# A change to a kernel

A Trainium2 kernel in raw Bass. Each change is traced through the code before it is run; then its result is given, and at the end why.

## The inputs

From the reference program:

~~~python
kernel_name = 'mk_adaln_d1_jaxref_r8_69dcf3'
~~~

The reference program's inputs, by name, type and shape:

~~~text
L0_attn_x: float32 [8, 512, 128]
L0_attn_Wq: float32 [128, 128]
L0_attn_Wk: float32 [128, 128]
L0_attn_Wv: float32 [128, 128]
L0_attn_Wo: float32 [128, 128]
L0_attn_Wg1: float32 [128, 8]
L0_attn_Wg2: float32 [8, 128]
L0_attn_ln_w: float32 [128]
L0_attn_ln_b: float32 [128]
L0_ffn_ln1_w: float32 [128]
L0_ffn_ln1_b: float32 [128]
L0_ffn_w_qkv: float32 [128, 384]
L0_ffn_w_proj: float32 [128, 128]
L0_ffn_ln2_w: float32 [128]
L0_ffn_ln2_b: float32 [128]
L0_ffn_gate_w: float32 [128, 8]
L0_ffn_gate_b: float32 [8]
L0_ffn_w1: float32 [8, 128, 512]
L0_ffn_w2: float32 [8, 512, 128]
L0_c: float32 [8, 128]
L0_wmod: float32 [128, 768]
~~~

## The kernel

This version passes the check below. Parts that the changes do not touch are left out, as marked.

~~~python
from contextlib import ExitStack
import numpy as np
import concourse.bass as bass
from concourse import mybir
F32 = mybir.dt.float32
F32R = mybir.dt.float32r
U32 = mybir.dt.uint32
ALU = mybir.AluOpType
ACT = mybir.ActivationFunctionType
AX = mybir.AxisListType.X
P = 128
HEADS = 16
HD = P // HEADS
E = 8
# ... lines 15 to 30 left out
LN_X_AT, T_X_AT, QKV_AT, GATE_AT, ROPE_AT, T_QK_AT = 58, 65, (67, 68, 69, 70), 72, 74, 80
END = 1000
UNITS = 19
class Stage:
    def __init__(self, steps):
        self.steps, self.at = steps, 0
    def go_on(self, slot):
        while self.at <= slot:
            self.at = next(self.steps, END)
def is_row(row, n):
    return isinstance(row, int) and row == n
EPS = 1e-5
HG = 4
HJ = HEADS // HG
QR = 32
TILES = 32
REGION = (TILES + 1) * P
SLOT_TILES = TILES + E
RING = 8
Z, RESIDUAL, GATE, TOKEN = slice(0, P), slice(P, 2 * P), slice(2 * P, 3 * P), slice(3 * P, 3 * P + 1)
SLOT = 3 * P + 1
# ... lines 52 to 89 left out
def build(nc, a, out, scratch, slots):
    B, S, D = a["x"].shape
# ... lines 92 to 97 left out
    with ExitStack() as ctx:
        def sb(name, shape, dt=F32):
            return ctx.enter_context(nc.sbuf_tensor(name, shape, dt))
        def sem(name):
            return ctx.enter_context(nc.semaphore(name))
        table = sb("table", [P, TABLE_COLS])
        def const(name):
            s, n = TABLE[name]
            return table[:, s:s + n]
        ident = const("ident")
        attn_w = sb("attn_w", [P, 4 * P])
        attn_wo = sb("attn_wo", [P, P])
        msa_w = sb("msa_w", [P, 3 * P])
        rep_w = sb("rep_w", [P, 2, HG, HJ, 4, HD])
# ... lines 112 to 115 left out
        minus_half = sb("minus_half", [P, NT])
# ... lines 117 to 121 left out
        ident_r = sb("ident_r", [P, P], F32R)
# ... lines 123 to 138 left out
        rows = sb("rows", [P, NT, SLOT])
# ... lines 140 to 143 left out
        v_heads = sb("v_heads", [P, NT, HG, HJ * (QR + HD)])
        qT = sb("qT", [P, S])
        kT = sb("kT", [P, S])
        exps = sb("exps", [P, EXP_RING, HJ, S])
# ... lines 148 to 151 left out
        q_blocks = sb("q_blocks", [P, 2, HEADS, P])
        spare = q_blocks[:, :, :, :].rearrange("p c h n -> p (c h n)")
        scores_m = sb("scores_m", [P, 2, 4, 4, P])
        state = sb("state", [P, 3, P])
        gate1_wT, gate2_w = (spare[0:HD, n * P:(n + 1) * P] for n in (12, 13))
        mod, modt = (spare[0:B, n * 6 * P:(n + 1) * 6 * P] for n in range(2))
        x1 = sb("x1", [P, NT, P])
        vones = sb("vones", [P, NT, HEADS, QR])
        rounded = sb("rounded", [P, 2, S], F32R)
        kq_parts = sb("kq_parts", [P, 2 * HG, S], F32R)
        q_quads = sb("q_quads", [P, HG, HJ, S], F32R)
        negmax = sb("negmax", [P, HG, HJ, NT])
        shift = sb("shift", [P, HG, NT, HJ, 2], F32R)
        shiftT = sb("shiftT", [2 * HJ, 2, S], F32R)
        yT = sb("yT", [P, HG, S])
# ... lines 167 to 171 left out
        cum = sb("cum", [P, NT + 1, E])
# ... lines 173 to 177 left out
        def take(*shape, dt=F32):
            n = int(np.prod(shape))
            part = after_scores[:, used[0]:used[0] + n]
            used[0] += n
            assert used[0] <= HEADS * P
            if dt != F32:
                part = part.bitcast(dt)
            return part if len(shape) == 1 else part.rearrange(
# ... lines 186 to 199 left out
        pads_at = sb("pads_at", [P, E], U32)
        zT = vones[:, :, :, :].rearrange("p a b c -> p (a b c)")[:, 0:2 * P].rearrange("p (a b) -> p a b", b=P)
        y_tile = x
# ... lines 203 to 214 stand in the diff
        mod_ready = sem("mod_ready")
        mod_stored = sem("mod_stored")
# ... lines 217 to 222 stand in the diff
        pool_step = sem("pool_step")
        h_ready = sem("h_ready")
        transposed = sem("transposed")
# ... lines 226 to 236 left out
        qT_ready = sem("qT_ready")
        kT_ready = sem("kT_ready")
        blocks_ready = sem("blocks_ready")
        unit_mm = sem("unit_mm")
# ... lines 241 to 263 left out
        y_transposed = sem("y_transposed")
# ... lines 265 to 281 left out
        dve_step = sem("dve_step")
        cum_ready = sem("cum_ready")
        route_step = sem("route_step")
# ... lines 285 to 290 stand in the diff
        z_mm = sem("z_mm")
        zT_done = sem("zT_done")
        w1_copied = sem("w1_copied")
        up_mm = sem("up_mm")
        gelu_done = sem("gelu_done")
        down_mm = sem("down_mm")
        y_scaled = sem("y_scaled")
        y_done = sem("y_done")
# ... lines 299 to 305 stand in the diff
            return 6 + r % 2 if r < KEYS_67 else 5
        def max_tile(i, following, s):
            if i is not None and s < NQ:
# ... lines 309 to 315 left out
        def _(sp):
            def load(dst, src):
                sp.dma_start(dst, src).then_inc(loaded, 16)
            sp.dma_start(cT[:, :], a["cT"]).then_inc(c_loaded, 16)
            sp.dma_start(wmod, a["wmod"]).then_inc(c_loaded, 16)
            def load_x(row):
                sp.dma_start(x[:, :, :], a["x"][bass.ds(row, 1)].rearrange("a (t p) d -> p (a t) d", p=P))\
                    .then_inc(x_landed, 16)
            def mod_rows(row, first, count):
                return scratch[bass.ds(row, 1), first * P:(first + count) * P]
# ... lines 326 to 333 stand in the diff
            load_x(0)
            load(table[:, :], a["table"])
            load(gate1_wT[:, :], a["Wg1T"])
            load(gate2_w[:, :], a["Wg2"])
            load(attn_w[:, 0:P], a["Wq"])
            load(attn_w[:, P:2 * P], a["Wk"])
            load(attn_w[:, 2 * P:3 * P], a["Wv"])
            load(msa_w[:, :], a["w_qkv"])
            load(ln_cols[:, :], a["ln_cols"])
            load(attn_wo[:, :], a["Wo"])
            load(proj_w[:, :], a["w_proj"])
# ... lines 345 to 350 stand in the diff
                sp.wait_ge(x1_ready, row)
# ... lines 352 to 357 stand in the diff
                    if g == 2 and has_before:
                        sp.wait_ge(scattered, 16 * NT * i)
                        load_gb(i)
                    if g == 2 and has_inputs:
                        next_x(i + 2)
                    if g == 3 and has_inputs:
                        next_mod(i + 2)
                    sp.wait_ge(shiftT_ready, i * HG + g + 1)
                    for j in range(HJ):
                        r = QR * j + 3 * HD
                        sp.dma_start(q_quads[r:r + 2, g, j, :].bitcast(F32),
                                     shiftT[2 * j:2 * j + 2, g % 2, :].bitcast(F32)).then_inc(shift_landed[g % 2], 16)
# ... lines 370 to 373 left out
            softmax_row(0, False, True)
            with sp.Fori(1, B - 2) as i:
                softmax_row(i, True, True)
            softmax_row(B - 2, True, False)
            softmax_row(B - 1, True, False)
            sp.wait_ge(yT_ready, HG * B)
            sp.dma_start(w1, a["w1"].rearrange("e p n -> p e n")).then_inc(w_loaded, 16)
            sp.dma_start(w2, a["w2"].rearrange("e (t p) n -> p e t n", p=P)).then_inc(w_loaded, 16)
# ... lines 382 to 392 stand in the diff
                sp.dma_start(z_in[:, r, :], slots[bass.ds(at, P), :]).then_inc(z_landed[r], 16)
            for r in range(RING):
                load_z(r, r)
            with sp.Fori(1, SLOT_TILES // RING) as k:
                for r in range(RING):
                    sp.wait_ge(out_stored[r], 16 * k)
                    load_z(k * RING + r, r)
            for r in range(RING):
# ... lines 401 to 407 stand in the diff
            def pause(k, n):
                pool.wait_ge(paused[k], n + 1)
                nc.gpsimd.tensor_tensor(pauses[:, k:k + 1], minus_half[:, 0:1], minus_half[:, 1:2], ALU.mult)                    .then_inc(paused[k], 1)
            def rsqrt(ready, done, count):
                pool.wait_ge(ready, count)
                nc.gpsimd.tensor_tensor(rstd[:, :], vareps[:, :], minus_half[:, :], ALU.pow).then_inc(done, 1)
            def query_blocks(row, c):
                if c < 2:
                    pool.wait_ge(qT_ready, row + 1)
                else:
                    pool.wait_ge(unit_mm, row * UNITS + 5 * (c - 1))
                nc.gpsimd.tensor_tensor(q_blocks[:, c % 2], qT[:, c * P:(c + 1) * P].unsqueeze(1)
                                        .broadcast_to([P, HEADS, P]),
                                        const("head_mask").unsqueeze(2).broadcast_to([P, HEADS, P]), ALU.mult)\
# ... lines 422 to 428 stand in the diff
                                        mod_bc[:, CB - GA, :].unsqueeze(1).broadcast_to([P, NT, P]), ALU.mult)\
                    .then_inc(pool_step, 1)
                pool.wait_ge(pool_step, row + 1)
                nc.gpsimd.tensor_tensor(h[:, :, :], h[:, :, :],
                                        mod_bc[:, SB - GA, :].unsqueeze(1).broadcast_to([P, NT, P]), ALU.add)\
                    .then_inc(h_ready, 1)
            def query_quads(row, g):
                pool.wait_ge(parts_ready, row * 2 * HG + 2 * g + 2)
                nc.gpsimd.tensor_tensor(q_quads[:, g], kq_parts[:, 2 * g + 1, :].bitcast(F32).unsqueeze(1)
                                        .broadcast_to([P, HJ, S]),
                                        const("quad_mask").unsqueeze(2).broadcast_to([P, HJ, S]), ALU.mult)\
                    .then_inc(quads_ready, 1)
            def cross(row):
                heads = silu_qk[:, :, :].rearrange("p t (h d) -> p t h d", d=HD)
                crosses = tanh_qk[:, :, :].rearrange("p t (h d) -> p t h d", d=HD)
                sin = const("sin").rearrange("p (t d) -> p t d", d=HD).unsqueeze(2)
                hd2 = HD // 2
                pool.wait_ge(silu_ready, row * NT + NT)
                for d0, d1 in ((0, hd2), (hd2, 0)):
                    nc.gpsimd.tensor_tensor(crosses[:, :, :, d0:d0 + hd2], heads[:, :, :, d1:d1 + hd2],
                                            sin[:, :, :, d0:d0 + hd2].broadcast_to([P, NT, 2 * HEADS, hd2]), ALU.mult)\
# ... lines 450 to 458 left out
            def scatter(row):
# ... lines 460 to 462 left out
                for t in range(NT):
                    pool.indirect_dma_start(slots, bass.IndirectOffsetOnAxis(ap=slot[:, t:t + 1], axis=0),
                                            rows[:, t, :], None).then_inc(scattered, 16)
            def softmax_row(before, after, ahead):
                if after is not None:
                    query_blocks(after, 3)
                if before is not None:
                    rsqrt(var2_ready, rstd2_ready, before + 1)
                if before is not None:
                    finish(before)
                if after is not None:
                    rsqrt(var_ready, rstd_ready, after * LNS + LN_ATTN + 1)
                if before is not None:
                    scatter(before)
                if after is not None:
                    rsqrt(var_ready, rstd_ready, after * LNS + LN_X1 + 1)
                    modulate(after)
                    rsqrt(var_ready, rstd_ready, after * LNS + LN_H + 1)
                if ahead is not None:
                    rsqrt(var_ready, rstd_ready, ahead * LNS + LN_X + 1)
                if after is not None:
                    query_quads(after, 0)
                    query_quads(after, 1)
                if ahead is not None:
                    cross(ahead)
                if after is not None:
                    query_quads(after, 2)
                if ahead is not None:
                    for c in range(3):
                        query_blocks(ahead, c)
                if after is not None:
                    query_quads(after, 3)
# ... lines 495 to 500 stand in the diff
            softmax_row(None, 1, 2)
            with pool.Fori(1, B - 2) as i:
# ... lines 503 to 513 stand in the diff
                pool.indirect_dma_start(out_rows, bass.IndirectOffsetOnAxis(ap=z_in[:, r, TOKEN].bitcast(U32), axis=0),
                                        y_tile[:, r % 4, :], None, bounds_check=B * S - 1, oob_is_err=False)\
                    .then_inc(out_stored[r], 16)
            with pool.Fori(0, SLOT_TILES // RING) as k:
                for r in range(RING):
                    scatter_out(k * RING + r, r)
        @block.scalar
        def _(act):
            act.wait_ge(c_loaded, 32)
            nc.scalar.activation(cth[:, :], cT[:, :], ACT.Tanh, scale=0.5).then_inc(silu_c, 1)
            act.wait_ge(loaded, 16 * N_LOADS)
            def copy_T(row, n, dst, b, w, bias):
# ... lines 526 to 533 stand in the diff
                    act.wait_ge(qkv_mm, row * NT + t + 1)
                    nc.scalar.activation(tanh_qk[:, t, :], bank[:, t % 2, 0:2 * P], ACT.Tanh, scale=0.5)
                    nc.scalar.activation(v[:, t, :], bank[:, t % 2, 2 * P:3 * P], ACT.Identity)
                    nc.scalar.activation(v_heads[:, t].rearrange("p q (j n) -> p q j n", j=HJ)[:, :, :, 0:HD], bank[:, t % 2, 2 * P:3 * P].rearrange(
                        "p (q j d) -> p q j d", q=HG, d=HD), ACT.Identity).then_inc(tanh_ready, 1)
                yield GATE_AT + 1
                act.wait_ge(gate_mm, row + 1)
                nc.scalar.activation(tanh_gateT[:, :], bank[:, 0, :], ACT.Tanh, scale=0.5).then_inc(gate_ready, 1)
                yield T_QK_AT + 1
                act.wait_ge(q_transposed, row + 1)
                nc.scalar.activation(qT[:, :], bank[:, 0, :], ACT.Identity).then_inc(qT_ready, 1)
                yield T_QK_AT + 2
                act.wait_ge(k_transposed, row + 1)
                nc.scalar.activation(kT[:, :], bank[:, 1, :], ACT.Identity).then_inc(kT_ready, 1)
# ... lines 548 to 552 left out
            def keys(row):
                for r in range(2 * HG):
# ... lines 555 to 558 left out
                    sel = const(("k_sel", "q_sel")[r % 2])
                    nc.scalar.activation(rounded[:, r % 2, :], bank[:, key_bank(r), :], ACT.Identity,
                                         scale=sel[:, 0:1], bias=sel[:, 2:3]).then_inc(rounded_ready, 1)
            def values(row):
                yield VALUES_AT + 1
                act.wait_ge(vproj_mm, row + 1)
                nc.scalar.activation(vones[:, :, :, 0:HD],
                                     bank[:, 4, :].rearrange("p (t h d) -> p t h d", h=HEADS, d=HD),
# ... lines 567 to 582 left out
            def softmax_row(i, *stages):
                stages = [Stage(steps) for steps in stages]
                for s in range(HEAD, SLOTS):
                    for stage in stages:
                        stage.go_on(s)
                    if i is None:
                        continue
                    if s % 16 == SHIFT % 16 and SHIFT <= s < SHIFT + 16 * HG:
                        g = (s - SHIFT) // 16
                        act.wait_ge(shift_mm, i * HG + g + 1)
                        if g >= 2:
                            act.wait_ge(shift_landed[g % 2], i * 16 * HJ * 2 + 16 * HJ)
                        nc.scalar.activation(shiftT[:, g % 2, :], bank[0:2 * HJ, 5, :], ACT.Identity)\
                            .then_inc(shiftT_ready, 1)
                    m = s - LAG_S2
                    if 0 <= m < NQ:
                        w, j = divmod(m, HJ)
                        act.wait_ge(s2_mm, i * NQ + m + 1)
                        if j == 0 and w >= EXP_RING:
                            act.wait_ge(pv_mm, i * HG * NT + w + 1 - EXP_RING)
                        nc.scalar.activation(exps[:, w % EXP_RING, j, :], bank[:, 2 + m % 2, :], ACT.Exp, scale=SCALE)\
                            .then_inc(exp_ready, 1)
                    if m >= 27 and m % 16 == 11:
                        g = (m - 27) // 16
                        act.wait_ge(pv_mm, i * HG * NT + NT * (g + 1))
                        nc.scalar.activation(yT[:, g, :], bank[:, 4, :], ACT.Identity).then_inc(yT_ready, 1)
                for stage in stages:
                    stage.go_on(END - 1)
            softmax_row(None, inputs(0))
            softmax_row(None, linear(0), inputs(1), keys(0))
            softmax_row(0, values(0), carry(0, False), linear(1), inputs(2), keys(1))
            with act.Fori(1, B - 2) as i:
                softmax_row(i, finish(i - 1), values(i), carry(i, True), linear(i + 1), inputs(i + 2), keys(i + 1))
# ... lines 616 to 621 stand in the diff
                                     bias=ln_cols[:, 5:6]).then_inc(zT_done, 1)
            def activate(n, r):
                act.wait_ge(up_mm, n + 1)
# ... lines 625 to 627 left out
            with act.Fori(0, SLOT_TILES // RING - 1) as k:
                for r in range(RING):
                    copy_z(k * RING + r + 1, r + 1)
                    activate(k * RING + r, r)
            for n in range(SLOT_TILES - RING, SLOT_TILES):
# ... lines 633 to 636 left out
        def _(pe):
            mm = nc.tensor.matmul
            pe.wait_ge(silu_c, 2)
            mm(bank[0:B, 0, :], cth[:, :], wmod[:, 0:S], start=True, stop=True)
            for n in range(2):
                mm(bank[:, 3, n * B:(n + 1) * B], wmod[:, n * P:(n + 1) * P], cth[:, :], start=True, stop=True)
# ... lines 643 to 649 stand in the diff
                for t in range(NT):
                    last = nc.tensor.transpose(tile(bank[:, b, :], t), src(t), ident)
                last.then_inc(signal, 1)
            def unit(row, c, n):
                u = 5 * c + (n if c < NT - 1 or n == 0 else n - 1)
                if u >= 2:
                    pe.wait_ge(unit_taken, row * UNITS + u - 1)
                elif not is_row(row, 0):
# ... lines 658 to 666 left out
                last.then_inc(unit_mm, 1)
            def attend(row, c, core):
                if c >= 1:
                    pe.wait_ge(gated, row * NT + c)
                elif not is_row(row, 0):
# ... lines 672 to 676 left out
                pe.wait_ge(unit_taken, row * UNITS + min(5 * (c + 1), UNITS))
# ... lines 678 to 680 left out
                for n in range(4):
                    for q in range(HG):
                        last = mm(bank[QR * q:QR * (q + 1), 5, 0:P], v_heads[:, c, q, QR * n:QR * (n + 1)],
# ... lines 684 to 691 left out
            def inputs(row, core):
                yield T_X_AT
                pe.wait_ge(norm_ready, row * LNS + LN_X + 1)
                if core is not None:
                    pe.wait_ge(max_taken, core * NQ + NQ)
                elif row:
                    pe.wait_ge(kT_ready, row)
                transpose_tiles(0, lambda t: norm[:, t, :], transposed)
                for t in range(NT):
                    yield QKV_AT[t]
                    if t == 0:
                        pe.wait_ge(hT_ready, row * 3 + 1)
                    if t >= 2:
                        pe.wait_ge(silu_ready, row * NT + t - 1)
# ... lines 706 to 711 stand in the diff
                pe.wait_ge(rot_ready, row + 1)
                pe.wait_ge(gate_ready, row + 1)
                transpose_tiles(0, lambda t: rot[:, t, 0:P], q_transposed)
                yield T_QK_AT + 1
                transpose_tiles(1, lambda t: rot[:, t, P:2 * P], k_transposed)
                steps = sorted([(CHUNK_AT[c] + UNIT_AT[n], c, n) for c in range(2) for n in range(5)] +
                               [(ATTEND_AT[0], 0, None)], key=lambda step: step[:2])
                for at, c, n in steps:
                    yield at
                    if n is None:
                        attend(row, 0, None)
                    else:
                        if c == n == 0:
                            pe.wait_ge(kT_ready, row + 1)
                        unit(row, c, n)
# ... lines 727 to 746 left out
            def keys(row):
                for r in range(2 * HG):
# ... lines 749 to 753 left out
                    if r == KEYS_67:
                        if is_row(row, 0):
# ... lines 756 to 758 left out
                    mm(bank[:, key_bank(r), :], rep_w[:, 1 - r % 2, r // 2].rearrange("p j c d -> p (j c d)"),
                       hT[:, :], start=True, stop=True).then_inc(qkproj_mm, 1)
            def values(row, has_before):
# ... lines 762 to 765 left out
                for t in range(NT):
                    last = mm(tile(bank[:, 4, :], t), tile(hT, t), msa_w[:, 2 * P:3 * P], start=True, stop=True)
                last.then_inc(vproj_mm, 1)
            def transpose_y(row, g, b):
                pe.wait_ge(yT_ready, row * HG + g + 1)
                for t in range(NT):
                    last = nc.tensor.transpose(tile(bank[:, b, :], t), tile(yT[:, g], t), ident)
                last.then_inc(y_transposed, 1)
# ... lines 774 to 780 left out
            def finish(row, has_next):
# ... lines 782 to 805 left out
                mm(bank[:, 4, 2 * P:2 * P + NT * E], const("ones"), flat, start=True, stop=True).then_inc(counted, 1)
# ... lines 807 to 832 left out
            def shifted_scores(i, m):
                g, t, j = m // (NT * HJ), m // HJ % NT, m % HJ
                if m % 16 == 0:
                    pe.wait_ge(shift_landed[g % 2], i * 16 * HJ * 2 + 16 * HJ * (g // 2 + 1))
# ... lines 837 to 840 left out
            def weighted_values(i, n, has_before):
                w, j = divmod(n, HJ)
                g, t = divmod(w, NT)
                if j == 0:
                    pe.wait_ge(exp_ready, i * NQ + n + HJ)
# ... lines 846 to 855 left out
            def softmax_row(i, following, has_before, has_next, has_ahead, *stages):
                stages = [Stage(steps) for steps in stages]
                for s in range(HEAD, SLOTS):
                    row, a = max_tile(i, following, s)
                    if row is not None:
                        max_scores(row, a, has_ahead)
                    for stage in stages:
                        stage.go_on(s)
                    if i is None:
                        continue
                    if s % 16 == SHIFT % 16 and SHIFT <= s < SHIFT + 16 * HG:
                        shift_rows(i, (s - SHIFT) // 16, has_next)
                    if 0 <= s - LAG_S2 < NQ:
                        shifted_scores(i, s - LAG_S2)
                    if 0 <= s - LAG_S2 - LAG_PV:
                        weighted_values(i, s - LAG_S2 - LAG_PV, has_before)
                for stage in stages:
                    stage.go_on(END - 1)
            softmax_row(None, None, False, False, False, inputs(0, None))
            softmax_row(None, 0, False, True, True, linear(0, None), inputs(1, None), keys(0))
            softmax_row(0, 1, False, True, True, values(0, False), linear(1, 0), outputs(0), inputs(2, 0), keys(1))
            with pe.Fori(1, B - 2) as i:
                softmax_row(i, i + 1, True, True, True, finish(i - 1, True), values(i, True), linear(i + 1, i),
                            outputs(i), inputs(i + 2, i), keys(i + 1))
            softmax_row(B - 2, B - 1, True, True, False, finish(B - 3, True), values(B - 2, True),
                        linear(B - 1, B - 2), outputs(B - 2), keys(B - 1))
            softmax_row(B - 1, None, True, False, False, finish(B - 2, True), values(B - 1, True), outputs(B - 1))
            softmax_row(None, None, True, False, False, finish(B - 1, False))
            def transpose_z(k, r):
                k, r = k + r // RING, r % RING
                pe.wait_ge(z_landed[r], 16 * (k + 1))
                nc.tensor.transpose(bank[:, r % 2, 0:P], z_in[:, r, Z], ident).then_inc(z_mm, 1)
            def expert_of(n):
                return pe.value_load(expert[0:1, bass.ds(n, 1)], min_val=0, max_val=E - 1)
# ... lines 890 to 898 left out
            def down(n, r, is_first):
# ... lines 900 to 903 left out
                for t in range(HT):
                    last = mm(bank[:, 6 + r % 2, 0:P], tile(geluT[:, r % 2], t),
                              w2[:, bass.ds(e, 1), t, :].rearrange("p a n -> p (a n)"),
# ... lines 907 to 911 left out
            for n in range(RING):
# ... lines 913 to 916 left out
            with pe.Fori(1, SLOT_TILES // RING - 1) as k:
                for r in range(RING):
                    transpose_z(k, r + 1)
                    up(k * RING + r, r, False)
                    down(k * RING + r - 1, r - 1, False)
            for n in range(SLOT_TILES - RING, SLOT_TILES + 1):
# ... lines 923 to 927 left out
        @block.vector
        def _(dve):
# ... lines 930 to 940 stand in the diff
            dve.wait_ge(mod_step, 2)
            for n, m in enumerate((1, 4)):
# ... lines 943 to 956 left out
            V.tensor_scalar(all_mod_cols[:, :, 0], bank[:, 3, 0:B], 0.5, None, ALU.mult).then_inc(mod_step, 1)
            V.tensor_scalar(all_mod_cols[:, :, 1], bank[:, 3, B:2 * B], 0.5, 1.0, ALU.mult, ALU.add)\
# ... lines 959 to 974 stand in the diff
                instruction.then_inc(dve_step, 1)
            def settle():
                dve.wait_ge(dve_step, steps[0] + steps[1])
            def variances(at, src, eps, signal):
                for t in range(NT):
                    if t == 2:
                        yield at + 1
                    step(V.bn_stats(stats[:, t, :], src[:, t, :]))
                yield at + 2
# ... lines 984 to 995 left out
            def normalize(at, src, rstd_signal, count, signal, dst=norm):
                dve.wait_ge(rstd_signal, count)
                for t in range(NT):
                    if t == 2:
                        yield at + 1
                    last = V.tensor_scalar(dst[:, t, 0:P], src[:, t, :], moments[:, 0, t:t + 1], rstd[:, t:t + 1],
                                           ALU.subtract, ALU.mult)
                last.then_inc(signal, 1)
            def layer_norm(row, n, src, eps, free, count):
                at = (LN_X_AT, LN_ATTN_AT, LN_X1_AT, LN_H_AT)[n]
                yield from variances(at, src, eps, var_ready)
                at += LN_SLOTS
                yield at
                if free is not None:
                    dve.wait_ge(free, count)
                yield from normalize(at, src, rstd_ready, row * LNS + n + 1, norm_ready)
            def tiles(b):
                return bank[:, b, :].rearrange("p (t n) -> p t n", n=P)
            def take_unit(row, c, n):
                u = 5 * c + (n if c < NT - 1 or n == 0 else n - 1)
                dve.wait_ge(unit_mm, row * UNITS + u + 1)
                if n == 1:
                    V.tensor_tensor(state[:, c, :], bank[:, 6 + u % 2, 0:P], const("blockdiag"), ALU.mult)\
                        .then_inc(unit_taken, 1)
                    if c >= 1:
                        dve.wait_ge(unit_taken, row * UNITS + u + 1)
# ... lines 1022 to 1026 left out
                V.tensor_tensor(scores_m[:, c % 2, max(n - 1, 0)],
                                bank[:, 6 + u % 2, :].rearrange("p (h n) -> p h n", n=P),
                                const("causal").unsqueeze(1).broadcast_to([P, 4, P]), ALU.mult)\
# ... lines 1030 to 1035 left out
            def gate(row, c):
# ... lines 1037 to 1039 left out
                at = slice(c * P, (c + 1) * P)
                V.scalar_tensor_tensor(attnT[:, at], tanh_gateT[:, at], 1.0, bank[:, 5, 0:P], ALU.add, ALU.mult)\
                    .then_inc(gated, 1)
            def inputs(row):
                yield LN_X_AT
                dve.wait_ge(x_landed, 16 * row + 16)
                yield from layer_norm(row, LN_X, x, EPS, *((None, 0) if is_row(row, 0) else (transposed, 3 * row)))
                for t in range(NT):
                    yield QKV_AT[t] + 2
                    dve.wait_ge(tanh_ready, row * NT + t + 1)
                    V.scalar_tensor_tensor(silu_qk[:, t, :], tanh_qk[:, t, :], 1.0, bank[:, t % 2, 0:2 * P],
                                           ALU.add, ALU.mult).then_inc(silu_ready, 1)
                yield ROPE_AT
                dve.wait_ge(silu_ready, row * NT + NT)
                step(V.tensor_tensor(rot[:, :, :].rearrange("p t (h d) -> p t h d", d=HD),
                                     silu_qk[:, :, :].rearrange("p t (h d) -> p t h d", d=HD),
                                     const("cos").rearrange("p (t d) -> p t d", d=HD).unsqueeze(2)
                                     .broadcast_to([P, NT, 2 * HEADS, HD]), ALU.mult))
                yield ROPE_AT + 4
                settle()
                dve.wait_ge(crossed, 2 * row + 2)
                V.tensor_tensor(rot[:, :, :], rot[:, :, :], tanh_qk[:, :, :], ALU.add).then_inc(rot_ready, 1)
                steps = sorted([(CHUNK_AT[c] + UNIT_AT[n] + 1, c, n) for c in range(2) for n in range(5)] +
                               [(ATTEND_AT[0] + 1, 0, None)], key=lambda step: step[:2])
                for at, c, n in steps:
                    yield at
                    if n is None:
                        gate(row, 0)
                    else:
                        take_unit(row, c, n)
            def linear(row):
# ... lines 1071 to 1074 left out
                    gate(row, c)
                yield LN_ATTN_AT
                dve.wait_ge(attn_transposed, row + 1)
# ... lines 1078 to 1084 stand in the diff
                if not is_row(row, 0):
                    dve.wait_ge(carried, 2 * row)
                V.tensor_tensor(x1[:, :, :], x1_gated, x[:, :, :], ALU.add).then_inc(x1_ready, 1)
# ... lines 1088 to 1093 left out
            def keys(row, core):
                for r in range(2 * HG):
# ... lines 1096 to 1099 left out
                    V.scalar_tensor_tensor(kq_parts[:, r, :], bank[:, key_bank(r), :],
                                           const(("k_sel", "q_sel")[r % 2])[:, 1:2],
                                           rounded[:, r % 2, :].bitcast(F32), ALU.mult, ALU.add)\
                        .then_inc(parts_ready, 1)
            def divide(row, g, b):
                heads = slice(g * HJ, (g + 1) * HJ)
                dve.wait_ge(y_transposed, row * HG + g + 1)
                sums = bank[:, b, :].rearrange("p (t h r) -> p t h r", h=HJ, r=QR)
                step(V.reciprocal(recip[:, :, heads], sums[:, :, :, HD]))
                settle()
                V.tensor_tensor(y[:, :, :].rearrange("p t (h d) -> p t h d", d=HD)[:, :, heads], sums[:, :, :, 0:HD],
                                recip[:, :, heads].unsqueeze(3).broadcast_to([P, NT, HJ, HD]), ALU.mult)\
# ... lines 1112 to 1116 left out
            def finish(row):
# ... lines 1118 to 1129 left out
                V.tensor_copy(rows[:, :, TOKEN].rearrange("p t n -> p (t n)").bitcast(U32),
                              const("tokens")[:, bass.ds(row * NT, NT)])
                yield ROUTE_AT
                dve.wait_ge(logits_mm, row + 1)
                step(V.tensor_tensor(logits[:, :, :], bank[:, 4, 0:NT * E].rearrange("p (t e) -> p t e", e=E),
                                     router_b[:, :].unsqueeze(1).broadcast_to([P, NT, E]), ALU.add))
# ... lines 1136 to 1138 left out
                best_bc = best[:, :].unsqueeze(2).broadcast_to([P, NT, E])
                rank_bc = const("rank").unsqueeze(1).broadcast_to([P, NT, E])
# ... lines 1141 to 1152 left out
                for t in range(NT):
                    if t == 2:
                        yield COUNT_AT + 2
                    step(V.tensor_tensor(cum[:, t + 1, :], cum[:, t, :], bank[:, 4, 2 * P + t * E:2 * P + (t + 1) * E],
                                         ALU.add))
                    settle()
                V.tensor_tensor(place[:, :, :], cum[:, 0:NT, :],
# ... lines 1160 to 1163 left out
                step(V.tensor_copy(cum[:, 0, :], cum[:, NT, :]))
# ... lines 1165 to 1170 left out
                V.tensor_scalar(slot[:, :], slot_f[:, :], 0.0, float(E * REGION - 1), ALU.max, ALU.min)\
# ... lines 1172 to 1179 left out
            def softmax_row(i, following, *stages):
                stages = [Stage(steps) for steps in stages]
                for s in range(HEAD, SLOTS):
                    for stage in stages:
                        stage.go_on(s)
                    row, a = max_tile(i, following, s)
                    if row is not None:
                        g, j, t = a // (HJ * NT), a // NT % HJ, a % NT
                        dve.wait_ge(max_mm, row * NQ + a + 1)
                        V.tensor_reduce(negmax[:, g, j, t:t + 1], bank[:, a % 2, :], AX, ALU.max, negate=True)\
                            .then_inc(max_taken, 1)
                        if a % 16 == 15:
# ... lines 1192 to 1199 stand in the diff
            with dve.Fori(1, B - 2) as i:
                steps[:] = [(i - 1) * DVE_STEPS + so_far, 0]
                softmax_row(i, i + 1, finish(i - 1), linear(i + 1), outputs(i), inputs(i + 2), keys(i + 1, i))
                assert steps[1] == DVE_STEPS, steps
            steps[:] = [(B - 3) * DVE_STEPS + so_far, 0]
            softmax_row(B - 2, B - 1, finish(B - 3), linear(B - 1), outputs(B - 2), keys(B - 1, B - 2))
            softmax_row(B - 1, None, finish(B - 2), outputs(B - 1))
            softmax_row(None, None, finish(B - 1))
# ... lines 1208 to 1213 left out
            V.tensor_scalar(pads_at[:, :], cum[:, 0, :], 1.0, None, ALU.add).then_inc(pads_at_ready, 1)
            route(V.tensor_tensor(counts[:, :], cum[:, 0, :], const("regions"), ALU.subtract))
            route(V.tensor_tensor(over[:, :, :], counts[:, :].unsqueeze(2).broadcast_to([P, E, TILES]),
                                  const("tile_starts").unsqueeze(1).broadcast_to([P, E, TILES]), ALU.is_gt))
            route(V.tensor_reduce(tiles_of[:, :], over[:, :, :], AX, ALU.add))
            route(V.tensor_tensor(square[:, :, :], tiles_of[:, :].unsqueeze(1).broadcast_to([P, E, E]),
                                  const("upto").rearrange("p (a b) -> p a b", b=E), ALU.mult))
            route(V.tensor_reduce(ends[:, :], square[:, :, :], AX, ALU.add))
            ends_bc = ends[:, :].unsqueeze(1).broadcast_to([P, SLOT_TILES, E])
            route(V.tensor_tensor(past[:, :, :], const("slot_tiles").unsqueeze(2).broadcast_to([P, SLOT_TILES, E]),
# ... lines 1224 to 1227 left out
            V.tensor_scalar(region[:, :], expert_f[:, :], float(REGION), None, ALU.mult).then_inc(route_step, 1)
            count[0] += 1
            route(V.tensor_reduce(first[:, :], past_ends[:, :, :], AX, ALU.max))
            route(V.tensor_tensor(first[:, :], const("slot_tiles"), first[:, :], ALU.subtract))
            route(V.scalar_tensor_tensor(region[:, :], first[:, :], float(P), region[:, :], ALU.mult, ALU.add))
            V.tensor_scalar(tile_at[:, :], region[:, :], float(E * REGION), None, ALU.min).then_inc(experts_ready, 1)
            V.tensor_scalar(expert[:, :], expert_f[:, :], float(E - 1), None, ALU.min).then_inc(experts_ready, 1)
            def copy_w1(n, r, is_first):
                e = dve.value_load(expert[0:1, bass.ds(n, 1)], min_val=0, max_val=E - 1)
                if not is_first:
                    dve.wait_ge(up_mm, n - 1)
                V.tensor_copy(w1_tile[:, r % 2, :], w1[:, bass.ds(e, 1), :].rearrange("p a n -> p (a n)"))                    .then_inc(w1_copied, 1)
            def gate_y(k, r, is_first):
                n = k * RING + r
# ... lines 1242 to 1255 left out
            for r in range(RING):
                copy_w1(r + 2, r, False)
                gate_y(0, r, True)
            with dve.Fori(1, SLOT_TILES // RING - 1) as k:
                for r in range(RING):
                    copy_w1(k * RING + r + 2, r, False)
                    gate_y(k, r, False)
            for r in range(RING):
                n = SLOT_TILES - RING + r
# ... lines 1265 to 1267 left out
def kernel(**inputs):
# ... lines 1269 to 1285 left out
    slots = nc.dram_tensor("slots", (E * REGION + P, SLOT), F32).ap()
# ... lines 1287 to 1289 left out
~~~

## The check

Each version is built for the chip and then run in the instruction-level simulator with its race detector on. The run must end, and the outputs must be finite and agree with the reference within bounds. A version can fail by a data race, a semaphore race, a deadlock, NaN or inf, wrong values, a read of memory that it has not written, or a refusal by the build. The simulator fills memory that was never written with NaN and refuses most reads of bytes that still belong to an earlier tile.

## Change 1, to the kernel above

~~~diff
--- before.py
+++ after.py
@@ -203,12 +203,13 @@
         w1_tile = after_silu
         z_in = spare[:, 0:RING * SLOT].rearrange("p (r n) -> p r n", n=SLOT)
         geluT = yT[:, 0:2]
-        pads = yT[:, 2:4].rearrange("p a b -> p (a b)")[:, 0:SLOT]
+        pads = spare[:, RING * SLOT:(RING + 1) * SLOT]
         bank = ctx.enter_context(nc.psum_tensor("bank", [P, 8, S], F32))
         c_loaded = sem("c_loaded")
         loaded = sem("loaded")
         gate_w_mm = sem("gate_w_mm")
         prepared = sem("prepared")
+        zeroed = sem("zeroed")
         silu_c = sem("silu_c")
         mod_mm = sem("mod_mm")
         mod_step = sem("mod_step")
@@ -217,6 +218,7 @@
         paused = [sem(f"paused{n}") for n in range(2)]
         x_landed = sem("x_landed")
         mod_landed = sem("mod_landed")
+        cols_landed = sem("cols_landed")
         var_ready = sem("var_ready")
         rstd_ready = sem("rstd_ready")
         norm_ready = sem("norm_ready")
@@ -285,6 +287,7 @@
         pads_ready = sem("pads_ready")
         pads_at_ready = sem("pads_at_ready")
         padded = sem("padded")
+        padded_too = sem("padded_too")
         experts_ready = sem("experts_ready")
         w_loaded = sem("w_loaded")
         z_landed = [sem(f"z_landed{r}") for r in range(RING)]
@@ -299,7 +302,7 @@
         out_stored = [sem(f"out_stored{r}") for r in range(RING)]
         N_LOADS = 12
         SA, CA, GA, SB, CB, GB = range(6)
-        PREPARED = 1 + 4 + 2 + 2 * HG
+        PREPARED = 1 + 2 * HG + 1
         SLOTS = NQ + LAG_S2 + LAG_PV
         KEYS_67 = 6
         def key_bank(r):
@@ -326,8 +329,9 @@
             def load_mod(row):
                 sp.dma_start(mod_bc[:, :, :], mod_rows(row, GA, 3).rearrange("a (m d) -> a m d", d=P)
                              .broadcast_to([P, 3, P])).then_inc(mod_landed, 16)
+            def load_mod_cols(row):
                 sp.dma_start(mod_cols[:, :], all_mod_cols[:, bass.ds(row, 1), :].rearrange("p a n -> p (a n)"))\
-                    .then_inc(mod_landed, 16)
+                    .then_inc(cols_landed, 16)
             def load_gb(row):
                 sp.dma_start(rows[:, :, GATE], mod_rows(row, GB, 1).unsqueeze(1).broadcast_to([P, NT, P]))\
                     .then_inc(gb_landed, 16)
@@ -345,6 +349,7 @@
             load(router_w[:, :], a["gate_w"])
             load(router_b[:, :], a["gate_b"].unsqueeze(0).broadcast_to([P, E]))
             sp.wait_ge(mod_ready, 1)
+            load_mod_cols(0)
             sp.dma_start(scratch, mod[:, :]).then_inc(mod_stored, 16)
             sp.wait_ge(mod_stored, 16)
             def next_x(row):
@@ -352,6 +357,7 @@
                 load_x(row)
             def next_mod(row):
                 sp.wait_ge(h_ready, row)
+                load_mod_cols(row)
                 load_mod(row)
             def softmax_row(i, has_before, has_inputs):
                 for g in range(HG):
@@ -382,11 +388,12 @@
             sp.wait_ge(pads_ready, 2)
             sp.dma_start(slots[E * REGION:E * REGION + P, :], pads).then_inc(padded, 16)
             sp.wait_ge(pads_at_ready, 1)
-            for e in range(E):
+            for e in range(0, E, 2):
                 at = sp.value_load(pads_at[0:1, e:e + 1], min_val=0, max_val=E * REGION)
                 sp.dma_start(slots[bass.ds(at, P), :], pads).then_inc(padded, 16)
             sp.wait_ge(scattered, 16 * TILES)
-            sp.wait_ge(padded, 16 * (E + 1))
+            sp.wait_ge(padded, 16 * (E // 2 + 1))
+            sp.wait_ge(padded_too, 16 * E // 2)
             sp.wait_ge(experts_ready, 1)
             def load_z(n, r):
                 at = sp.value_load(tile_at[0:1, bass.ds(n, 1)], min_val=0, max_val=E * REGION)
@@ -401,7 +408,12 @@
                 sp.wait_ge(out_stored[r], 16 * SLOT_TILES // RING)
         @block.gpsimd
         def _(pool):
-            nc.gpsimd.memset(minus_half[:, :], -0.5).then_inc(prepared, 1)
+            nc.gpsimd.memset(minus_half[:, :], -0.5).then_inc(zeroed, 1)
+            nc.gpsimd.memset(v_heads[:, :, :, :].rearrange("p a b c -> p (a b c)"), 0.0).then_inc(zeroed, 1)
+            nc.gpsimd.memset(rep_w[:, :, :, :, :, :].rearrange("p a b c d e -> p (a b c d e)"), 0.0).then_inc(zeroed, 1)
+            nc.gpsimd.memset(vones[:, :, :, :].rearrange("p a b c -> p (a b c)"), 0.0).then_inc(zeroed, 1)
+            pool.wait_ge(zeroed, 4)
+            nc.gpsimd.memset(vones[:, :, :, HD:HD + 1].rearrange("p a b c -> p (a b c)"), 1.0).then_inc(zeroed, 1)
             nc.gpsimd.memset(pauses[:, :], 0.0).then_inc(paused[0], 1)
             pool.wait_ge(paused[0], 1)
             nc.gpsimd.memset(pauses[:, :], 0.0).then_inc(paused[1], 1)
@@ -422,7 +434,7 @@
                     .then_inc(blocks_ready, 1)
             def modulate(row):
                 pool.wait_ge(norm_ready, row * LNS + LN_X1 + 1)
-                pool.wait_ge(mod_landed, 32 * row + 32)
+                pool.wait_ge(mod_landed, 16 * row + 16)
                 if not is_row(row, 0):
                     pool.wait_ge(carried, 2 * row)
                 nc.gpsimd.tensor_tensor(h[:, :, :], norm[:, :, :],
@@ -495,6 +507,7 @@
             rsqrt(var_ready, rstd_ready, 1)
             pool.wait_ge(loaded, 16 * N_LOADS)
             cross(0)
+            pool.wait_ge(mod_stored, 16)
             for c in range(3):
                 query_blocks(0, c)
             softmax_row(None, 0, 1)
@@ -503,11 +516,11 @@
                 softmax_row(i - 1, i + 1, i + 2)
             softmax_row(B - 3, B - 1, None)
             softmax_row(B - 2, None, None)
-            softmax_row(B - 1, None, None)
-            pool.wait_ge(y_transposed, HG * B)
+            pool.wait_ge(unit_mm, UNITS * B)
             nc.gpsimd.memset(pads, 0.0).then_inc(pads_ready, 1)
             pool.wait_ge(pads_ready, 1)
             nc.gpsimd.memset(pads[:, TOKEN].bitcast(U32), B * S).then_inc(pads_ready, 1)
+            softmax_row(B - 1, None, None)
             def scatter_out(n, r):
                 pool.wait_ge(y_done, n + 1)
                 pause(1, n)
@@ -526,8 +539,10 @@
                 act.wait_ge(transposed, row * 3 + n + 1)
                 nc.scalar.activation(dst[:, :], bank[:, b, :], ACT.Identity, scale=w, bias=bias).then_inc(hT_ready, 1)
             def inputs(row):
+                if is_row(row, 0):
+                    act.wait_ge(zeroed, 2)
                 yield T_X_AT + 1
-                act.wait_ge(mod_landed, 32 * row + 32)
+                act.wait_ge(cols_landed, 16 * row + 16)
                 copy_T(row, 0, pT, 0, mod_cols[:, 1:2], mod_cols[:, 0:1])
                 for t in range(NT):
                     yield QKV_AT[t] + 1
@@ -616,6 +631,11 @@
             softmax_row(B - 2, finish(B - 3), values(B - 2), carry(B - 2, True), linear(B - 1), keys(B - 1))
             softmax_row(B - 1, finish(B - 2), values(B - 1), carry(B - 1, True))
             softmax_row(None, finish(B - 1))
+            act.wait_ge(pads_ready, 2)
+            act.wait_ge(pads_at_ready, 1)
+            for e in range(1, E, 2):
+                at = act.value_load(pads_at[0:1, e:e + 1], min_val=0, max_val=E * REGION)
+                act.dma_start(slots[bass.ds(at, P), :], pads).then_inc(padded_too, 16)
             def copy_z(n, r):
                 act.wait_ge(z_mm, n + 1)
                 nc.scalar.activation(zT[:, r % 2, :], bank[:, r % 2, 0:P], ACT.Identity, scale=ln_cols[:, 4:5],
@@ -643,7 +663,6 @@
             mm(bank[0:B, 1, 0:2 * P], cth[:, :], wmod[:, S:6 * P], start=True, stop=True).then_inc(mod_mm, 1)
             pe.wait_ge(loaded, 16 * N_LOADS)
             mm(bank[:, 2, 0:P], gate1_wT[:, :], gate2_w[:, :], start=True, stop=True).then_inc(gate_w_mm, 1)
-            pe.wait_ge(prepared, PREPARED)
             def tile(T, t):
                 return T[:, t * P:(t + 1) * P]
             def transpose_tiles(b, src, signal):
@@ -706,6 +725,9 @@
                     mm(bank[:, t % 2, 0:3 * P], tile(pT, t), attn_w[:, 0:3 * P], start=True, stop=True)\
                         .then_inc(qkv_mm, 1)
                 yield GATE_AT
+                if is_row(row, 0):
+                    pe.wait_ge(prepared, PREPARED)
+                    pe.wait_ge(zeroed, 5)
                 pe.wait_ge(silu_ready, row * NT + NT - 1)
                 mm(bank[:, 0, :], attn_w[:, 3 * P:4 * P], pT[:, :], start=True, stop=True).then_inc(gate_mm, 1)
                 yield T_QK_AT
@@ -930,11 +952,6 @@
             V = nc.vector
             dve.wait_ge(silu_c, 1)
             V.scalar_tensor_tensor(cth[:, :], cth[:, :], 1.0, cT[:, :], ALU.add, ALU.mult).then_inc(silu_c, 1)
-            V.memset(rep_w[:, :, :, :, :, :].rearrange("p a b c d e -> p (a b c d e)"), 0.0).then_inc(prepared, 1)
-            V.memset(vones[:, :, :, :].rearrange("p a b c -> p (a b c)"), 0.0).then_inc(prepared, 1)
-            V.memset(v_heads[:, :, :, :].rearrange("p a b c -> p (a b c)"), 0.0).then_inc(prepared, 1)
-            dve.wait_ge(prepared, 4)
-            V.memset(vones[:, :, :, HD:HD + 1].rearrange("p a b c -> p (a b c)"), 1.0).then_inc(prepared, 1)
             dve.wait_ge(mod_mm, 1)
             V.tensor_scalar(mod[:, 0:S], bank[0:B, 0, :], 0.5, None, ALU.mult).then_inc(mod_step, 1)
             V.tensor_scalar(mod[:, S:6 * P], bank[0:B, 1, 0:2 * P], 0.5, None, ALU.mult).then_inc(mod_step, 1)
@@ -959,16 +976,6 @@
                 .then_inc(mod_step, 1)
             dve.wait_ge(mod_step, 14)
             V.memset(y[:, 0, 0:1], 0.0).then_inc(mod_ready, 1)
-            dve.wait_ge(loaded, 16 * N_LOADS)
-            V.tensor_copy(ident_r[:, :], ident).then_inc(prepared, 1)
-            V.tensor_copy(cum[:, 0, :], const("regions")).then_inc(cum_ready, 1)
-            for part in range(2):
-                for g in range(HG):
-                    src = msa_w[:, part * P + g * QR:part * P + (g + 1) * QR].rearrange("p (j d) -> p j d", d=HD)
-                    V.tensor_copy(rep_w[:, part, g, :, 0:3, :], src.unsqueeze(2).broadcast_to([P, HJ, 3, HD]))\
-                        .then_inc(prepared, 1)
-            dve.wait_ge(gate_w_mm, 1)
-            V.tensor_copy(attn_w[:, 3 * P:4 * P], bank[:, 2, 0:P]).then_inc(prepared, 1)
             steps = [0, 0]
             def step(instruction):
                 steps[1] += 1
@@ -1078,7 +1085,7 @@
                 yield from layer_norm(row, LN_ATTN, tiles(6), 4 * EPS, None, 0)
                 yield X1_AT
                 dve.wait_ge(out_mm, row + 1)
-                dve.wait_ge(mod_landed, 32 * row + 32)
+                dve.wait_ge(mod_landed, 16 * row + 16)
                 step(V.tensor_tensor(x1_gated, tiles(6), mod_bc[:, 0, :].unsqueeze(1).broadcast_to([P, NT, P]), ALU.mult))
                 yield X1_AT + 1
                 settle()
@@ -1192,8 +1199,21 @@
                             split_maxima(row, g)
                 for stage in stages:
                     stage.go_on(END - 1)
+            first_inputs = Stage(inputs(0))
+            first_inputs.go_on(T_X_AT)
+            dve.wait_ge(loaded, 16 * N_LOADS)
+            V.tensor_copy(ident_r[:, :], ident).then_inc(prepared, 1)
+            V.tensor_copy(cum[:, 0, :], const("regions")).then_inc(cum_ready, 1)
+            dve.wait_ge(zeroed, 3)
+            for part in range(2):
+                for g in range(HG):
+                    src = msa_w[:, part * P + g * QR:part * P + (g + 1) * QR].rearrange("p (j d) -> p j d", d=HD)
+                    V.tensor_copy(rep_w[:, part, g, :, 0:3, :], src.unsqueeze(2).broadcast_to([P, HJ, 3, HD]))\
+                        .then_inc(prepared, 1)
+            dve.wait_ge(gate_w_mm, 1)
+            V.tensor_copy(attn_w[:, 3 * P:4 * P], bank[:, 2, 0:P]).then_inc(prepared, 1)
             dve.wait_ge(cum_ready, 1)
-            softmax_row(None, None, inputs(0))
+            first_inputs.go_on(END - 1)
             softmax_row(None, 0, linear(0), inputs(1), keys(0, None))
             softmax_row(0, 1, linear(1), outputs(0), inputs(2), keys(1, 0))
             so_far = steps[1]
~~~

### Trace

1. The diff, hunk by hunk.
- `pads` moves from `yT[:, 2:4]` to `spare[:, RING * SLOT:(RING + 1) * SLOT]`; new semaphores `zeroed`, `cols_landed`, `padded_too`.
- `PREPARED` becomes `1 + 2 * HG + 1`.
- SP: `mod_cols` gets its own DMA on `cols_landed`; `mod_landed` now grows by 16 a row. `load_mod_cols(0)` is issued after `mod_ready`, and `next_mod` calls both loads.
- SP stores pads for e = 0, 2, 4, 6 and waits for both pad counts.
- Pool: zero fills of `v_heads`, `rep_w`, `vones`, plus the ones column; `modulate` waits 16 a row; `wait_ge(mod_stored, 16)` before `query_blocks(0, c)`; the pad fills come before the last `softmax_row`.
- ACT: waits `zeroed` 2 and `cols_landed`; stores pads for e = 1, 3, 5, 7.
- PE: the `prepared` wait moves to `GATE_AT` of row 0, with `zeroed` 5.
- DVE: fills removed, preparation moved after the first layer norm, which runs through `first_inputs`.

2. Does the new `pads` fit? `q_blocks` holds 2*16*128 = 4096 floats. RING*SLOT = 8*385 = 3080, and 9*385 = 3465. It is inside the buffer and beside `z_in` (0 to 3079), with no overlap. It lies in q_blocks chunk 1 (2048 to 4095). `mod` and `modt` end at 1536, and the gate weights at 1792.

3. Who still uses chunk 1 when Pool fills it? The last writer is `query_blocks(B-1, 3)` on Pool itself, in `softmax_row(B - 3, B - 1, None)`. The readers are PE's units, and `pool.wait_ge(unit_mm, UNITS * B)` is met only when all 19 units of every row are done; those matmuls depend on `blocks_ready`, so the last write is complete too. Can that wait block for ever? PE's `linear(B-1)` runs beside core B-2, and what Pool owes it (`query_blocks`, `modulate`, `rsqrt` for LN_ATTN, LN_X1 and LN_H of row B-1) was issued by the end of the `B - 3` call. Pool's `finish(B-1)` comes later and no unit needs it. No cycle.

4. The second fill writes TOKEN after `pads_ready` 1, and the DMAs wait for 2. Nothing writes those columns afterwards: `z_in` stops at 3079 and `geluT` is in yT. Whether another name lies on spare past 3080 is in left-out lines; none printed does.

5. Pad stores. The destination starts at `pads_at[e]`, at most 4096 tokens past e*REGION; plus 128 rows that reaches (e+1)*REGION at most. So stores from SP and ACT for neighbouring experts are disjoint. The fixed one starts at E*REGION, and scatter is clamped to E*REGION-1. Scatter of the last row may be in flight beside the fixed store, but on other rows; the other eight start past the final counts. Counts: SP issues 1+4 = 5, and `16 * (E // 2 + 1)` = 80. ACT issues 4 = 64, and `16 * E // 2` = 64. Both are full sums, so no partial DMA completion can satisfy them. ACT is a legal HWDGE issuer by the Trainium skill's DMA page.

6. Can ACT's new waits deadlock? `pads_ready` comes from Pool before its last row, and `pads_at_ready` from DVE after `finish(B-1)`. ACT's `finish(B - 1)` stands before these waits, and `copy_z` comes after. SP's z loads wait for `padded_too`, which needs only the above. It closes.

7. `mod_cols`. Row 0: `mod_ready` follows `dve.wait_ge(mod_step, 14)`, which covers the writes of `all_mod_cols`. ACT waits 16 for row 0, 32 for row 1, and 16*row+16 generally. `load_mod_cols(row)` waits `h_ready >= row`; h of row-1 lies behind x1, attention and pT of row-1, so ACT has read the old columns, and the previous column load has landed. Two loads are therefore never in flight together. The call of `load_mod(0)` is in left-out lines; the printed counts agree with exactly one column load per row.

8. `mod_bc`: one DMA a row; `modulate` and x1 on DVE wait 16*row+16 directly. ACT reads no `mod_bc` in the printed lines.

9. ACT's old `mod_landed` wait also kept q_blocks off `mod` while it was being stored: `qT_ready` followed it. Is that order lost? `load_mod_cols(0)` lands without the store, so yes by that path. `pool.wait_ge(mod_stored, 16)` stands before `query_blocks(0, 0)`, which restores it. Gate weights (1536 to 1791): the reading matmul precedes q's transposes on PE, which complete in order, and `qT_ready` follows those.

10. Pool fills. `zeroed` goes 1 minus_half, 2 v_heads, 3 rep_w, 4 vones, 5 ones. Could 2 be met by another fill? A Pool instruction completes when all eight cores are done, and each core takes its work in order, so completions are in order. The ones write waits for 4, which also covers `minus_half` before `rsqrt` and `pause`. All targets are SBUF, legal for Pool.

11. Readers and writers of the fills: ACT writes v_heads after `zeroed` 2. DVE writes rep_w after 3. ACT writes vones after `vproj_mm`, which is behind PE's wait for 5. PE reads v_heads in `attend`, after `GATE_AT`. Nothing printed places the earlier cT, cth or wmod on those buffers; their declarations are left out.

12. `prepared`: ident_r 1, rep_w copies 8, attn_w 1, total 10; PREPARED = 1+8+1 = 10. What does PE do before it? Transposes into bank 0 with `ident`, then QKV with attn_w 0:3P, both covered by `loaded`. Banks 0 and 1 were last read by DVE for `mod`, finished before `mod_step` 14; `norm_ready` 1 is incremented later on DVE, and PE waits for it. Bank 2 is read by DVE into attn_w 3P:4P while PE writes only banks 0 and 1, so there is no bank collision. The gate matmul, the first reader of 3P:4P, is after the wait.

13. DVE stage by hand: at = 0, then 58, then the variances at 59 and 60, the normalize slots, `norm_ready`, then `QKV_AT[0] + 2` = 69 > 65, stop. Even if LN_SLOTS were larger, the remainder runs at `go_on(END - 1)`, and nothing in the preparation waits for it. `rstd_ready` 1 comes from Pool's first `rsqrt`, before Pool waits `loaded`. `steps = [0, 0]` and the helpers are defined earlier, and the step total is unchanged. The left-out lines of `variances` could read a loaded table; the printed ones take immediates and x.

14. Cycle at start: DVE needs `loaded`, `zeroed` 3 and `gate_w_mm`, the last issued by PE before `inputs(0)`. PE's t = 2 waits `silu_ready` 1, produced after the preparation; PE then waits `prepared`, already issued. No cycle. `cum_ready` is incremented before its wait.

15. Weighing: no fault follows from the printed lines. The riskiest access is the `pads` fill in q_blocks chunk 1, closed by `pool.wait_ge(unit_mm, UNITS * B)`; next is the overwrite of `mod`, closed by `pool.wait_ge(mod_stored, 16)`. The remaining doubt is in hidden aliases. The forecast is that the version passes.

Verdict before the run: it passes the check (chance of passing: 85 in 100).

### Result

The version passed the check.

## Why change 1 passed

A near version failed with a data race:

~~~text
RaceCondition: Single-core race (core 0)
WRITE(q_blocks) without proper synchronization with prior op READ(q_blocks) that updates mod_stored to 16, but this WRITE only waited on mod_stored >= 0. The prior op is SDMA packets on HWDGE queue of SP (qSPDynamicHW) engines 0,1,2,3,4,5,6,7 (#16 on engine 0).
Prior Instruction I-69 :  SP DMACopy out=[dt.float32@modulation_set:[[768, 8], [1, 768]]] in=[dt.float32@q_blocks_set:[[4096, 8], [1, 768]]] queue=qSPDynamicHW mode=Copy oob_is_err=True cce_op=AluOpType.bypass single_packet=False ant_dge_precooked=True  update:S[mod_stored]+=16
[cut]
~~~

From that version to this one:

~~~diff
--- before.py
+++ after.py
@@ -508,4 +508,5 @@
             pool.wait_ge(loaded, 16 * N_LOADS)
             cross(0)
+            pool.wait_ge(mod_stored, 16)
             for c in range(3):
                 query_blocks(0, c)
~~~

The easiest place to break is the storage under `mod`. `mod` is `spare[0:B, ...]`, the first 768 floats of `q_blocks`. SP copies it out with `sp.dma_start(scratch, mod[:, :]).then_inc(mod_stored, 16)`, and Pool later overwrites it in `query_blocks(0, 0)`.

In the kernel before the change, ACT's row-0 wait `act.wait_ge(mod_landed, 32 * row + 32)` covered a load from `scratch`. SP issued that load after `sp.wait_ge(mod_stored, 16)` (its row-0 call is left out), so the later `qT_ready` implied a finished store. The change makes ACT wait `cols_landed`. `load_mod_cols(0)` is issued before the store and reads `all_mod_cols`, so `qT_ready` no longer says anything about the store.

`pool.wait_ge(mod_stored, 16)` before `query_blocks(0, c)` restores the order. Without that line the near version failed: the WRITE to `q_blocks` had waited only for `mod_stored >= 0`, against I-69, the DMACopy reading 8 rows of 768. The writer is cut from the message; it is likely Pool's `query_blocks(0, 0)`.

The deciding rule is in the message: the overwrite must be ordered after the DMA that reads `mod`, here by its increment of `mod_stored` to 16; and by the Trainium skill's DMA page a partial count does not say that the transfer is done. The moved `pads` stay safe by `pool.wait_ge(unit_mm, UNITS * B)`; a version without that wait was not run.

On a chip. No chip run of this version is shown, and a pass in the simulator leaves that open.

The trace in hindsight. The forecast was right. Step 9 decided it: it found the order lost through `cols_landed` and the line that restores it, and the near version's message confirms that hazard. Steps 4, 7, 11 and 13 rested partly on left-out lines: other names on `spare` past 3080, the row-0 call of `load_mod`, the declarations of `cT`, `cth` and `wmod`, and the body of `variances`. The pass settles those doubts for the simulator only.

To carry over. When a consumer's wait is moved from a load that came after a store to a load that does not, check every buffer whose reuse relied on the old chain, above all a DMA's source under another name, and require that the overwrite is still ordered after the store, here by a wait for its full count.
